# A change to a kernel

A Trainium2 kernel in raw Bass. Each change is traced through the code before it is run; then its result is given, and at the end why.

## The inputs

The reference program's inputs, by name, type and shape:

~~~text
L0_attn_x: float32 [2, 2048, 128]
L0_attn_Wq: float32 [128, 128]
L0_attn_Wk: float32 [128, 128]
L0_attn_Wv: float32 [128, 128]
L0_attn_Wo: float32 [128, 128]
L0_attn_delta: float32 [128]
L0_attn_G1: float32 [128, 64]
L0_attn_G2: float32 [64, 128]
L0_attn_norm_w: float32 [128]
L0_ffn_wqkv: float32 [2, 128, 1536]
L0_ffn_q_scale: float32 [2, 64]
L0_ffn_k_scale: float32 [2, 64]
L0_ffn_wo: float32 [2, 512, 128]
L0_ffn_ln_g: float32 [2, 128]
L0_ffn_ln_b: float32 [2, 128]
L0_ffn_w1: float32 [2, 128, 682]
L0_ffn_b1: float32 [2, 682]
L0_ffn_w2: float32 [2, 341, 128]
L0_ffn_b2: float32 [2, 128]
L0_c: float32 [2, 128]
L0_wmod: float32 [128, 768]
L1_attn_W_A: float32 [16, 128]
L1_attn_W_V: float32 [128, 128]
L1_attn_W_O: float32 [128, 128]
L1_attn_b_O: float32 [128]
L1_ffn_gate_w: float32 [16, 128]
L1_ffn_expert_w: float32 [16, 128, 128]
L1_ffn_expert_b: float32 [16, 128]
L1_c: float32 [2, 128]
L1_wmod: float32 [128, 768]
~~~

## The kernel

This version passes the check below. Parts that the changes do not touch are left out, as marked.

~~~python
from contextlib import ExitStack
from typing import Callable, NamedTuple
import concourse.bass as bass
import numpy as np
from concourse import mybir
F32 = mybir.dt.float32
BF16 = mybir.dt.bfloat16
U32 = mybir.dt.uint32
ALU = mybir.AluOpType
ACT = mybir.ActivationFunctionType
AX_X = mybir.AxisListType.X
P = 128
B, T, E = 2, 2048, 128
NT = T // P
TILES = B * NT
BANK = 512
LN_EPS = 1e-5
RING = 4
# ... lines 19 to 22 left out
MAX_EXP = float(np.exp(20.0))
MAX_SIG = 1e18
DEPTH, WH, WD, WIN = 2, 8, 64, 64
INNER = WH * WD
QK_SCALE = 8.0
NEG = -1e30
HID = int(E * 4 * 2 / 3)
HCH = [(0, 128), (128, 128), (256, HID - 256)]
CH, CD = 16, 8
NE = 16
class Steps:
    def __init__(self, sem, *names):
        self.sem, self.names, self.n = sem, names, 0
# ... lines 36 to 40 left out
    def at(self, name, i):
        if isinstance(i, int):
            i = min(i, TILES - 1)
        return (i + self.base + PRIMED) * len(self.names) + self.names.index(name) + 1
# ... lines 45 to 47 left out
def pipeline(eng, stages, n=TILES):
    lag = max(k for _, k in stages)
    start = -(-lag // RING) * RING
    for s in range(start):
        for f, k in stages:
            if 0 <= s - k:
                f(s - k, (s - k) % RING)
    with eng.Fori(0, (n - start) // RING) as j:
        for u in range(RING):
            for f, k in stages:
                f(j * RING + (start + u - k), (start + u - k) % RING)
    for s in range(n, n + lag):
        for f, k in stages:
            if s - k < n:
                f(s - k, (s - k) % RING)
# ... lines 63 to 66 left out
def row_tiles(ap):
    return ap.rearrange("b (n p) e -> p (b n) e", p=P)
class Core:
    def __init__(self, nc, ctx, inp):
        self.nc, self.ctx, self.inp = nc, ctx, inp
        self.psum = ctx.enter_context(nc.psum_tensor("psum", [P, 8, BANK], F32))
        self.bank = [self.psum[:, k, :] for k in range(8)]
        sb = self.sb(ctx)
# ... lines 75 to 80 stand in the diff
    def sb(self, ctx):
        return lambda name, shape, dt=F32: ctx.enter_context(self.nc.sbuf_tensor(name, shape, dt))
    def steps(self, ctx, name, *names):
        return Steps(ctx.enter_context(self.nc.semaphore(name)), *names)
    def sem(self, ctx, name):
        return ctx.enter_context(self.nc.semaphore(name))
SA, CA, GA, SB, CB, GB = range(6)
def setup(c, load_next):
    nc, inp = c.nc, c.inp
    with ExitStack() as ctx:
        sb = c.sb(ctx)
        cT = sb("cT", [P, 4])
        wmod = sb("wmod", [P, 2, 6 * E])
        ex = sb("ex", [P, 4])
        sig = sb("sig", [P, 4])
        silu = sb("silu", [P, 4])
        lhs = sb("silu_bc", [P, 4, P])
        sign = sb("sign", [P, 2, B, 2, E])
# ... lines 99 to 104 stand in the diff
        with nc.Block() as block:
            @block.sync
            def _(sp):
                for k, name in enumerate(("L0_c", "L1_c")):
                    sp.dma_start(cT[:, 2 * k:2 * k + 2], inp[name].rearrange("b e -> e b")).then_inc(loaded, 16)
                for k, name in enumerate(("L0_wmod", "L1_wmod")):
                    sp.dma_start(wmod[:, k, :], inp[name]).then_inc(loaded, 16)
                sp.dma_start(c.ident[:, :], inp["ident"]).then_inc(loaded, 16)
# ... lines 113 to 117 left out
                inverse(gp)
            @block.scalar
            def _(act):
                act.wait_ge(loaded, 16 * LOADS)
                nc.scalar.activation(ex[:, :], cT[:, :], ACT.Exp, scale=-1.0).then_inc(act_done, 1)
                flat = c.mod[:, :, :, :, :].rearrange("p k b m e -> p (k b) (m e)")
                for r in range(4):
                    act.wait_ge(pe_done, r + 1)
# ... lines 126 to 131 stand in the diff
                dve.wait_ge(act_done, 1)
                nc.vector.tensor_scalar(ex[:, :], ex[:, :], 1.0, None, ALU.add).then_inc(vec, 1)
                dve.wait_ge(vec, 2)
                nc.vector.reciprocal(sig[:, :], ex[:, :]).then_inc(vec, 1)
                dve.wait_ge(vec, 3)
                nc.vector.tensor_tensor(silu[:, :], cT[:, :], sig[:, :], ALU.mult).then_inc(vec, 1)
                dve.wait_ge(vec, 4)
# ... lines 139 to 145 stand in the diff
                    sg = sign[:, r // 2, r % 2, :, :]
                    nc.vector.tensor_scalar(sg, m[:, r, :, 2, :], 0.0, 2.0, ALU.is_ge, ALU.mult).then_inc(vec, 1)
                    mag = m[:, r, :, 2, :]
                    dve.wait_ge(vec, 5 + 5 * r + 2)
                    nc.vector.scalar_tensor_tensor(out=mag, in0=mag, scalar=-1.0, in1=mag, op0=ALU.mult,
                                                   op1=ALU.max).then_inc(vec, 1)
                    dve.wait_ge(vec, 5 + 5 * r + 3)
                    nc.vector.tensor_scalar(mag, mag, 0.25, None, ALU.max).then_inc(vec, 1)
                    dve.wait_ge(vec, 5 + 5 * r + 4)
                    nc.vector.scalar_tensor_tensor(out=m[:, r, :, 2, :], in0=sg, scalar=-1.0,
# ... lines 156 to 161 stand in the diff
                for r in range(4):
# ... lines 163 to 168 stand in the diff
    tmp = sb(f"{tag}_stats_tmp", [P, 3, TILES])
    vec = c.sem(ctx, f"{tag}_stats_vec")
    pool = c.sem(ctx, f"{tag}_stats_pool")
    n, step = TILES, 8
    def on_vector(dve):
        with dve.Fori(0, n // step) as j:
            for u in range(step):
                i = j * step + u
# ... lines 177 to 180 left out
        nc.vector.tensor_tensor(s, me, mo, ALU.add).then_inc(vec, 1)
        nc.vector.tensor_tensor(d, me, mo, ALU.subtract).then_inc(vec, 1)
        nc.vector.tensor_tensor(v, ve, vo, ALU.add).then_inc(vec, 1)
# ... lines 184 to 187 left out
        nc.vector.scalar_tensor_tensor(out=v, in0=d, scalar=E / 4.0, in1=v, op0=ALU.mult,
                                       op1=ALU.add).then_inc(vec, 1)
        dve.wait_ge(vec, n + 6)
        nc.vector.tensor_scalar(v, v, 1.0 / E, LN_EPS, ALU.mult, ALU.add).then_inc(vec, 1)
# ... lines 192 to 196 left out
def normalize(c, st, rows, i):
    c.nc.vector.tensor_scalar(rows, c.x[:, i, :], c.mean[:, bass.ds(i, 1)], c.rstd[:, bass.ds(i, 1)],
                              ALU.subtract, ALU.mult).then_inc(st("norm"), 1)
def modulate(c, eng, st, rows, i, block, shift, scale):
    b = i // NT
    eng.tensor_tensor(rows, rows, c.mod[:, block, b, scale, :], ALU.mult).then_inc(st("scaled"), 1)
    eng.wait_ge(st.sem, st.at("scaled", i))
    eng.tensor_tensor(rows, rows, c.mod[:, block, b, shift, :], ALU.add).then_inc(st("shifted"), 1)
def linear_attention(c):
    nc, inp, bk = c.nc, c.inp, c.bank
# ... lines 207 to 209 left out
    with ExitStack() as ctx:
        sb = c.sb(ctx)
# ... lines 212 to 214 left out
        wog = sb("la_wog", [P, B, E])
# ... lines 216 to 218 left out
        ones = sb("la_ones", [P, P])
        reset = sb("la_reset", [P, TILES])
        state = sb("la_state", [P, P])
        ring = lambda name, *shape: sb("la_" + name, [P, RING, *shape])
        rows, hT, v, g1T, y = (ring(n, P) for n in ("rows", "hT", "v", "g1T", "y"))
        ex = ring("ex", 2, P)
        ln = ring("ln", 2, P)
        sg = ring("sg", 2, P)
        kq = ring("kq", 2, P)
        cum = ring("cum", P)
        last = ring("last", 1)
        dist = ring("dist", NLEV, P)
        dec = ring("dec", NLEV + 1, P)
        qe, ke = ring("qe", NLEV, P), ring("ke", NLEV, P)
        dstart, dend = ring("dstart", P), ring("dend", P)
        qs, kend, kendT = ring("qs", P), ring("kend", P), ring("kendT", P)
        attn = ring("attn", GH, P)
        eg, lg, sgate = ring("eg", E), ring("lg", E), ring("sgate", E)
        og, osq, oT = ring("og", E), ring("osq", E), ring("oT", E)
        ms, rr = ring("ms", GH), ring("rr", GH)
        loaded, pre = c.sem(ctx, "la_loaded"), c.sem(ctx, "la_pre")
        st = lambda name, *names: c.steps(ctx, "la_" + name, *names)
        v_norm, g_norm = st("v_norm", "norm"), st("g_norm", "scaled", "shifted")
        p_h, a_h = st("p_h", "hT"), st("a_h", "hT")
# ... lines 243 to 262 left out
        every = [v_norm, g_norm, p_h, a_h, p_proj, a_proj, v_clip, a_sig, v_kq, g_dist, a_dec, v_qk, g_qk, p_att,
# ... lines 264 to 289 left out
        with nc.Block() as block:
            @block.vector
            def _(dve):
                def norm(i, u):
                    dve.wait_ge(p_h.sem, p_h.at("hT", i - RING))
                    normalize(c, v_norm, rows[:, u, :], i)
                def clip(k, name, bound):
                    def f(i, u):
                        dve.wait_ge(a_proj.sem, a_proj.at(name, i))
                        nc.vector.tensor_scalar_min(ex[:, u, k, :], ex[:, u, k, :], bound).then_inc(v_clip(name), 1)
# ... lines 300 to 313 left out
                def scaled(i, u):
# ... lines 315 to 320 left out
                    def f(i, u):
                        dve.wait_ge(p_att.sem, p_att.at(level_step[k], i))
                        if k:
                            dve.wait_ge(v_att.sem, v_att.at(f"m{k - 1}", i))
                        dve.nop(nofuse=True)
                        nc.vector.copy_predicated(attn[:, u, :, :], rows_bc(masks[:, k, :], GH), level[k])\
                          .then_inc(v_att(f"m{k}"), 1)
# ... lines 328 to 346 left out
                def residual(i, u):
# ... lines 348 to 355 left out
            def _(gp):
# ... lines 357 to 385 left out
                def shift(i, u):
                    gp.wait_ge(v_norm.sem, v_norm.at("norm", i))
                    modulate(c, nc.gpsimd, g_norm, rows[:, u, :], i, 0, SA, CA)
                pipeline(gp, [(inverse_rms, 7), (ends, 4), (distances, 3), (shift, 0)])
            @block.scalar
            def _(act):
                def kend_rows(i, u):
                    act.wait_ge(p_att.sem, p_att.at("gate", i))
                    nc.scalar.activation(kendT[:, u, :], tr[:, 0:P], ACT.Copy).then_inc(a_kend("kendT"), 1)
# ... lines 395 to 402 left out
                def o_columns(i, u):
                    act.wait_ge(p_oT.sem, p_oT.at("oT", i))
                    nc.scalar.activation(oT[:, u, :], tr[:, P:2 * P], ACT.Copy).then_inc(a_oT("oT"), 1)
                def decays(i, u):
                    act.wait_ge(v_kq.sem, v_kq.at("last", i))
                    nc.scalar.activation(dstart[:, u, :], cum[:, u, :], ACT.Exp, scale=-1.0,
                                         bias=reset[:, bass.ds(i, 1)]).then_inc(a_dec("start"), 1)
# ... lines 410 to 418 left out
                def projections(i, u):
# ... lines 420 to 425 left out
                    nc.scalar.activation(y[:, u, :], proj[:, P:2 * P], ACT.Copy).then_inc(a_proj("y"), 1)
                    nc.scalar.activation(v[:, u, :], proj[:, 2 * P:3 * P], ACT.Copy).then_inc(a_proj("v"), 1)
                    nc.scalar.activation(g1T[0:GD, u, :], proj[0:GD, 3 * P:4 * P], ACT.Copy)\
                      .then_inc(a_proj("g1"), 1)
                def sigmoids(i, u):
                    act.wait_ge(v_clip.sem, v_clip.at("exy", i))
                    nc.scalar.activation(ln[:, u, :, :], ex[:, u, :, :], ACT.Ln, bias=1.0).then_inc(a_sig("ln"), 1)
                    act.wait_ge(a_sig.sem, a_sig.at("ln", i))
                    nc.scalar.activation(sg[:, u, :, :], ln[:, u, :, :], ACT.Exp, scale=-1.0).then_inc(a_sig("sg"), 1)
                def gate(i, u):
                    act.wait_ge(v_att.sem, v_att.at("clip", i))
                    nc.scalar.activation(lg[:, u, :], eg[:, u, :], ACT.Ln, bias=1.0).then_inc(a_gate("ln"), 1)
                    act.wait_ge(a_gate.sem, a_gate.at("ln", i))
                    nc.scalar.activation(sgate[:, u, :], lg[:, u, :], ACT.Exp, scale=-1.0).then_inc(a_gate("sg"), 1)
                def h_columns(i, u):
                    act.wait_ge(p_h.sem, p_h.at("hT", i))
                    nc.scalar.activation(hT[:, u, :], small[:, 0:P], ACT.Copy).then_inc(a_h("hT"), 1)
# ... lines 443 to 446 left out
            def _(pe):
# ... lines 448 to 481 left out
                def project(i, u):
                    pe.wait_ge(a_h.sem, a_h.at("hT", i))
# ... lines 484 to 496 left out
                def h_turn(i, u):
                    pe.wait_ge(g_norm.sem, g_norm.at("shifted", i))
                    pe.wait_ge(a_h.sem, a_h.at("hT", i - 1))
                    nc.tensor.transpose(small[:, 0:P], rows[:, u, :], c.ident[:, :]).then_inc(p_h("hT"), 1)
                pipeline(pe, [(project, 2), (h_turn, 1), (output, 6), (o_turn, 7), (o_project, 7), (scores, 5)])
def start_layers(c, y, phases):
    nc = c.nc
    with ExitStack() as ctx:
        normed = c.sem(ctx, "sl_normed")
        statistics, inverse = row_statistics(c, ctx, "sl")
        shifted = [c.sem(ctx, f"sl_shifted{b}") for b in range(B)]
        def modulate_batch(eng, b):
            t = y[:, b * NT:b * NT + NT, :]
            eng.tensor_tensor(t, t, rows_bc(c.mod[:, 0, b, CB, :], NT), ALU.mult).then_inc(shifted[b], 1)
            eng.wait_ge(shifted[b], 1)
            eng.tensor_tensor(t, t, rows_bc(c.mod[:, 0, b, SB, :], NT), ALU.add).then_inc(shifted[b], 1)
            eng.wait_ge(shifted[b], 2)
# ... lines 514 to 527 left out
        with nc.Block() as block:
# ... lines 529 to 542 left out
            def _(gp):
                gp.wait_ge(normed, NT)
                modulate_batch(nc.gpsimd, 1)
def end_layers(c, y):
    nc = c.nc
    with ExitStack() as ctx:
        done = c.sem(ctx, "el_done")
        with nc.Block() as block:
            @block.vector
            def _(dve):
                for b in range(B):
# ... lines 554 to 557 left out
                    nc.vector.tensor_tensor(c.x[:, t, :], c.x[:, t, :], y[:, t, :], ALU.add).then_inc(done, 1)
# ... lines 559 to 565 left out
def windowed_attention(c, y, ctx):
    nc, inp, bk = c.nc, c.inp, c.bank
    sb = c.sb(ctx)
# ... lines 569 to 573 left out
    bias = sb("wa_bias", [P, 2, P], BF16)
    identb = sb("wa_identb", [P, P], BF16)
    keep = sb("wa_keep", [P, TILES + 1])
    ring = lambda name, *shape: sb("wa_" + name, [P, RING, *shape])
    rows, hT = ring("rows", E), ring("hT", P + 1)
# ... lines 579 to 592 left out
    st = lambda name, *names: c.steps(ctx, "wa_" + name, *names)
    g_stage = st("g_stage", "rows")
    p_h, a_h = st("p_h", "hT"), st("a_h", "lo", "hi", "carry")
# ... lines 596 to 604 left out
    v_max = st("v_max", "m0", "nb0", "m1", "nb1")
    a_exp = st("a_exp", *[f"e{h}" for h in (*range(0, WH, 2), *range(1, WH, 2))])
# ... lines 607 to 611 left out
    every = [v_vlo, g_stage, p_h, a_h, p_qkv, a_sq, v_rot, v_ss, g_rot, v_scale, p_turn, a_turn, p_sim, v_max, a_exp,
# ... lines 613 to 642 left out
    def run(l, meanwhile):
# ... lines 644 to 647 left out
        with nc.Block() as block:
# ... lines 649 to 655 left out
                    gp.wait_ge(p_h.sem, p_h.at("hT", i - RING))
                    gp.nop(nofuse=True)
                    nc.gpsimd.tensor_copy(rows[:, u, :], y[:, i, :]).then_inc(g_stage("rows"), 1)
# ... lines 659 to 676 left out
            def _(dve):
# ... lines 678 to 691 left out
                    dve.wait_ge(v_ss.sem, v_ss.at("sum", i))
# ... lines 693 to 697 left out
                def scale(i, u):
# ... lines 699 to 723 left out
                def residual(i, u):
# ... lines 725 to 735 left out
            def _(act):
# ... lines 737 to 748 left out
                def turned(name, dst):
                    def f(i, u):
                        act.wait_ge(p_turn.sem, p_turn.at(name, i))
                        nc.scalar.activation(dst[:, u % 2, :, :].rearrange("p c t -> p (c t)"), turn_bank, ACT.Copy)\
                          .then_inc(a_turn(name), 1)
                        if name == "kT":
                            blocks = turn_bank.rearrange("p (c t) -> p c t", t=P)
                            nc.scalar.activation(kbT[:, u % 2, :, 0:WIN], blocks[:, :, 0:WIN], ACT.Copy)\
                              .then_inc(a_turn("kfT"), 1)
                            nc.scalar.activation(kbT[:, (u + 1) % 2, :, WIN:P], blocks[:, :, WIN:P], ACT.Copy,
                                                 scale=keep[:, bass.ds(i + 1, 1)]).then_inc(a_turn("kbT"), 1)
# ... lines 760 to 765 left out
                def h_columns(i, u):
                    h = E // 2
                    act.wait_ge(p_h.sem, p_h.at("hT", i))
# ... lines 769 to 771 left out
                    nc.scalar.activation(hT[h:P, u, 0:1], hT[h:P, (u - 1) % RING, P:P + 1], ACT.Copy,
                                         scale=keep[h:P, bass.ds(i, 1)]).then_inc(a_h("carry"), 1)
                def exps(r):
                    def f(i, u):
                        act.wait_ge(v_max.sem, v_max.at(f"nb{r}", i))
                        for h in range(r, WH, 2):
                            k = h // 2
                            nc.scalar.activation(pr[:, u % 2, h, :], (even, odd)[r][:, P * k:P * k + P], ACT.Exp,
                                                 bias=nb[:, u, h:h + 1], scale=rq[:, u, h:h + 1],
                                                 accum_out=rs[:, u, h:h + 1]).then_inc(a_exp(f"e{h}"), 1)
# ... lines 782 to 786 left out
            def _(pe):
# ... lines 788 to 820 left out
                def turn_p(r):
                    name, bank = (("even", even), ("odd", odd))[r]
                    def f(i, u):
                        pe.wait_ge(a_exp.sem, a_exp.at(f"e{WH - 2 + r}", i))
                        for k in range(WH // 2):
                            m = nc.tensor.transpose(bank[:, P * k:P * k + P], pr[:, u % 2, 2 * k + r, :],
                                                    c.ident[:, :])
                        m.then_inc(p_pT(name), 1)
# ... lines 829 to 846 left out
                def turn_h(i, u):
                    pe.wait_ge(g_stage.sem, g_stage.at("rows", i))
                    pe.wait_ge(v_y.sem, v_y.at("y", i - 8))
                    pe.wait_ge(a_h.sem, a_h.at("carry", i - 1))
                    nc.tensor.transpose(hw_bank[:, 0:P], rows[:, u, :], c.ident[:, :]).then_inc(p_h("hT"), 1)
# ... lines 852 to 871 left out
def gated_mlp(c, y, ctx):
    nc, inp, bk = c.nc, c.inp, c.bank
    sb = c.sb(ctx)
# ... lines 875 to 879 left out
    ring = lambda name, *shape: sb("ml_" + name, [P, RING, *shape])
    rows, hT, hn, hnT = ring("rows", E), ring("hT", P + 1), ring("hn", E), ring("hnT", P)
# ... lines 882 to 884 left out
    st = lambda name, *names: c.steps(ctx, "ml_" + name, *names)
    g_stage = st("g_stage", "rows")
    p_h, a_h = st("p_h", "hT"), st("a_h", "lo", "hi", "carry")
# ... lines 888 to 892 left out
    p_up = st("p_up", "g", "a")
# ... lines 894 to 896 left out
    every = [g_stage, p_h, a_h, p_back, v_ln, g_ln, v_hn, p_hn, a_hn, p_up, a_gelu, v_mul, p_down, v_y]
# ... lines 898 to 921 left out
        eng.nop(nofuse=True)
    def run(l, meanwhile):
        for s in every:
            s.base = l * TILES
        h_bank, back_bank, hn_bank, g_bank, a_bank, y_bank = bk[0:6]
        with nc.Block() as block:
# ... lines 928 to 931 left out
            def _(gp):
                def stage(i, u):
                    gp.wait_ge(p_h.sem, p_h.at("hT", i - RING))
                    gp.nop(nofuse=True)
                    nc.gpsimd.tensor_copy(rows[:, u, :], y[:, i, :]).then_inc(g_stage("rows"), 1)
# ... lines 937 to 942 left out
            def _(dve):
# ... lines 944 to 956 left out
                def multiply(i, u):
                    dve.wait_ge(p_up.sem, p_up.at("a", i))
                    for k, (_, w) in enumerate(HCH):
                        dve.wait_ge(a_gelu.sem, a_gelu.at(f"g{k}", i))
                        nc.vector.scalar_tensor_tensor(out=mT[0:w, u, k, :], in0=a_bank[0:w, P * k:P * k + P],
                                                       scalar=b1[0:w, 0, k:k + 1], in1=gl[0:w, u, k, :],
                                                       op0=ALU.add, op1=ALU.mult).then_inc(v_mul(f"m{k}"), 1)
                def residual(i, u):
                    dve.wait_ge(p_down.sem, p_down.at("y", i))
                    nc.vector.tensor_tensor(y[:, i, :], y[:, i, :], y_bank[:, 0:E], ALU.add).then_inc(v_y("y"), 1)
# ... lines 967 to 969 left out
            def _(act):
                def h_columns(i, u):
                    h = E // 2
                    act.wait_ge(p_h.sem, p_h.at("hT", i))
                    nc.scalar.activation(hT[0:h, u, 0:P], h_bank[0:h, 0:P], ACT.Copy).then_inc(a_h("lo"), 1)
                    nc.scalar.activation(hT[h:P, u, 1:P + 1], h_bank[h:P, 0:P], ACT.Copy).then_inc(a_h("hi"), 1)
                    act.wait_ge(a_h.sem, a_h.at("hi", i - 1))
                    nc.scalar.activation(hT[h:P, u, 0:1], hT[h:P, (u - 1) % RING, P:P + 1], ACT.Copy,
                                         scale=keep[h:P, bass.ds(i, 1)]).then_inc(a_h("carry"), 1)
                def hn_columns(i, u):
                    act.wait_ge(p_hn.sem, p_hn.at("hnT", i))
                    nc.scalar.activation(hnT[:, u, :], hn_bank[:, 0:P], ACT.Identity, scale=lng[:, 0:1],
                                         bias=lng[:, 1:2]).then_inc(a_hn("hnT"), 1)
                def gelu(i, u):
                    act.wait_ge(p_up.sem, p_up.at("g", i))
                    for k, (_, w) in enumerate(HCH):
                        nc.scalar.activation(gl[0:w, u, k, :], g_bank[0:w, P * k:P * k + P], ACT.Gelu,
                                             bias=b1[0:w, 1, k:k + 1]).then_inc(a_gelu(f"g{k}"), 1)
# ... lines 988 to 991 left out
            def _(pe):
# ... lines 993 to 1004 left out
                def turn_back(i, u):
                    pe.wait_ge(a_h.sem, a_h.at("carry", i))
                    pe.wait_ge(v_hn.sem, v_hn.at("hn", i - 1))
                    nc.tensor.transpose(back_bank[:, 0:P], hT[:, u, 0:P], c.ident[:, :]).then_inc(p_back("h"), 1)
                def turn_h(i, u):
                    pe.wait_ge(g_stage.sem, g_stage.at("rows", i))
                    pe.wait_ge(a_h.sem, a_h.at("carry", i - 1))
                    nc.tensor.transpose(h_bank[:, 0:P], rows[:, u, :], c.ident[:, :]).then_inc(p_h("hT"), 1)
                def up(i, u):
                    pe.wait_ge(a_hn.sem, a_hn.at("hnT", i))
                    for name, bank, off in (("g", g_bank, HID), ("a", a_bank, 0)):
# ... lines 1016 to 1022 left out
                        m.then_inc(p_up(name), 1)
# ... lines 1024 to 1026 left out
def causal_convolution(c):
    nc, inp, bk = c.nc, c.inp, c.bank
    PAIRS = B * CH
    with ExitStack() as ctx:
        sb = c.sb(ctx)
# ... lines 1032 to 1038 left out
        zmax, zneg, zsum, zrec = (sb(f"cv_{n}", [CH, B]) for n in ("zmax", "zneg", "zsum", "zrec"))
        vall, oall = sb("cv_v", [P, B, 2, NT, E]), sb("cv_o", [P, TILES, E])
        ring = lambda name, *shape: sb("cv_" + name, [P, RING, *shape])
        rows, hT, orow, oT = (ring(n, w) for n, w in (("rows", P), ("hT", 2 * P), ("orow", P), ("oT", P)))
# ... lines 1043 to 1047 left out
        st = lambda name, *names: c.steps(ctx, "cv_" + name, *names)
        v_norm, g_norm = st("v_norm", "norm"), st("g_norm", "scaled", "shifted")
        p_h, a_h = st("p_h", "hT"), st("a_h", "hT")
# ... lines 1051 to 1055 left out
        toep_in = [c.sem(ctx, f"cv_toep_in{u}") for u in range(RING)]
# ... lines 1057 to 1089 left out
        with nc.Block() as block:
            @block.vector
            def _(dve):
                def norm(i, u):
                    dve.wait_ge(p_h.sem, p_h.at("hT", i - RING))
# ... lines 1095 to 1097 left out
            def _(gp):
                def shift(i, u):
                    gp.wait_ge(v_norm.sem, v_norm.at("norm", i))
                    modulate(c, nc.gpsimd, g_norm, rows[:, u, :], i, 1, SA, CA)
                pipeline(gp, [(shift, 0)])
            @block.tensor
            def _(pe):
                def turn_h(i, u):
                    pe.wait_ge(g_norm.sem, g_norm.at("shifted", i))
                    pe.wait_ge(a_h.sem, a_h.at("hT", i - 2))
                    nc.tensor.transpose(bk[u % 2][:, 0:P], rows[:, u, :], c.ident[:, :])
                    nc.tensor.matmul(bk[u % 2][:, P:2 * P], rows[:, u, :], flip[:, :], start=True, stop=True)\
                      .then_inc(p_h("hT"), 1)
                def project(i, u):
                    pe.wait_ge(a_h.sem, a_h.at("hT", i))
# ... lines 1113 to 1119 left out
            def _(act):
                def h_columns(i, u):
                    act.wait_ge(p_h.sem, p_h.at("hT", i))
                    nc.scalar.activation(hT[:, u, :], bk[u % 2][:, 0:2 * P], ACT.Copy).then_inc(a_h("hT"), 1)
                def outputs(i, u):
                    act.wait_ge(p_zv.sem, p_zv.at("v", i))
                    zflat = zs[:, :, :].rearrange("h b t -> h (b t)")
                    nc.scalar.activation(zflat[:, bass.ds(i * P, P)], bk[2 + u % 2][0:CH, 0:P], ACT.Copy,
                                         scale=float(CD ** -0.5)).then_inc(a_zv("z"), 1)
# ... lines 1129 to 1132 left out
        with nc.Block() as block:
            @block.scalar
            def _(act):
                for b in range(B):
                    act.wait_ge(vec, 2 * b + 2)
                    nc.scalar.activation(zs[:, b, :], zs[:, b, :], ACT.Exp, bias=zneg[:, b:b + 1],
                                         accum_out=zsum[:, b:b + 1]).then_inc(expo, 1)
            @block.sync
            def _(sp):
                def fetch(s, u):
                    sp.wait_ge(p_conv.sem, p_conv.at("o", s - RING))
# ... lines 1144 to 1146 left out
                for b in range(B):
                    sp.wait_ge(vec, 2 * B + 2 * b + 2)
                    sp.dma_start(zpad[b * CH:b * CH + CH, P:P + T], zs[:, b, :]).then_inc(spread, 16)
                sp.wait_ge(spread, 16 * (B + 1))
                pipeline(sp, [(fetch, 0)], n=PAIRS)
                sp.nop(nofuse=True)
            @block.tensor
            def _(pe):
                def convolve(s, u):
                    pe.wait_ge(toep_in[u], (s // RING) * 16 + 16)
# ... lines 1157 to 1159 left out
                    for m in range(NT):
                        v = vflat[:, bass.ds(b * (2 * NT) + (NT - m), NT), bass.ds(h * CD, CD)]
                        mm = nc.tensor.matmul(bk[u % 2][:, 0:P].rearrange("p (n d) -> p n d", d=CD),
                                              toep[:, u, P * m:P * m + P], v, start=m == 0, stop=m == NT - 1)
                    mm.then_inc(p_conv("o"), 1)
                pipeline(pe, [(convolve, 0)], n=PAIRS)
            @block.vector
            def _(dve):
                def keep(s, u):
                    dve.wait_ge(p_conv.sem, p_conv.at("o", s))
                    b, h = s // CH, s % CH
                    nc.vector.tensor_copy(oall[:, bass.ds(b * NT, NT), bass.ds(h * CD, CD)],
                                          bk[u % 2][:, 0:P].rearrange("p (n d) -> p n d", d=CD))\
                      .then_inc(v_conv("o"), 1)
                for b in range(B):
                    nc.vector.tensor_reduce(zmax[:, b:b + 1], zs[:, b, :], AX_X, ALU.max).then_inc(vec, 1)
                    dve.wait_ge(vec, 2 * b + 1)
                    nc.vector.tensor_scalar(zneg[:, b:b + 1], zmax[:, b:b + 1], -1.0, None, ALU.mult)\
                      .then_inc(vec, 1)
                for b in range(B):
                    dve.wait_ge(expo, b + 1)
                    nc.vector.reciprocal(zrec[:, b:b + 1], zsum[:, b:b + 1]).then_inc(vec, 1)
                    dve.wait_ge(vec, 2 * B + 2 * b + 1)
                    nc.vector.tensor_scalar(zs[:, b, :], zs[:, b, :], zrec[:, b:b + 1], None, ALU.mult)\
                      .then_inc(vec, 1)
                pipeline(dve, [(keep, 0)], n=PAIRS)
        with nc.Block() as block:
            @block.gpsimd
            def _(gp):
                def stage(i, u):
                    gp.wait_ge(p_oT.sem, p_oT.at("oT", i - RING))
                    gp.nop(nofuse=True)
                    nc.gpsimd.tensor_copy(orow[:, u, :], oall[:, i, :]).then_inc(g_o("rows"), 1)
                pipeline(gp, [(stage, 0)])
            @block.tensor
            def _(pe):
                def turn_o(i, u):
                    pe.wait_ge(g_o.sem, g_o.at("rows", i))
                    pe.wait_ge(a_oT.sem, a_oT.at("oT", i - 2))
                    nc.tensor.transpose(bk[u % 2][:, 0:P], orow[:, u, :], c.ident[:, :]).then_inc(p_oT("oT"), 1)
                def project(i, u):
                    pe.wait_ge(a_oT.sem, a_oT.at("oT", i))
                    pe.wait_ge(v_x.sem, v_x.at("x", i - 2))
                    nc.tensor.matmul(bk[2 + u % 2][:, 0:P], oT[:, u, :], wog[:, i // NT, :], start=True, stop=True)\
                      .then_inc(p_wo("wo"), 1)
                pipeline(pe, [(turn_o, 0), (project, 1)])
            @block.scalar
            def _(act):
                def o_columns(i, u):
                    act.wait_ge(p_oT.sem, p_oT.at("oT", i))
                    nc.scalar.activation(oT[:, u, :], bk[u % 2][:, 0:P], ACT.Copy).then_inc(a_oT("oT"), 1)
                pipeline(act, [(o_columns, 0)])
            @block.vector
            def _(dve):
                def residual(i, u):
                    x = c.x[:, i, :]
                    nc.vector.tensor_tensor(x, x, bog[:, i // NT, :], ALU.add).then_inc(v_x("bias"), 1)
                    dve.wait_ge(v_x.sem, v_x.at("bias", i))
                    dve.wait_ge(p_wo.sem, p_wo.at("wo", i))
                    nc.vector.tensor_tensor(x, x, bk[2 + u % 2][:, 0:P], ALU.add).then_inc(v_x("x"), 1)
                pipeline(dve, [(residual, 1)])
def experts(c, out_ap):
    nc, inp, bk = c.nc, c.inp, c.bank
    with ExitStack() as ctx:
        sb = c.sb(ctx)
        w_in = sb("ex_w_in", [P, NE, E])
        wT = sb("ex_wT", [P, NE * E])
# ... lines 1227 to 1254 stand in the diff
            def _(sp):
                sp.dma_start(w_in[...], inp["L1_ffn_expert_w"].rearrange("e d h -> d e h")).then_inc(loaded, 16)
                sp.dma_start(gate_in[...], inp["L1_ffn_gate_w"]).then_inc(loaded, 16)
# ... lines 1258 to 1270 stand in the diff
                statistics(dve)
                dve.wait_ge(loaded, 64)
                src = b_in[...]
                for k in range(3):
                    nc.vector.tensor_copy(b_parts[:, k, :], src).then_inc(pre, 1)
                    if k < 2:
                        dve.wait_ge(pre, 2 * k + 1)
                        nc.vector.tensor_tensor(b_rest[:, k, :], src, b_parts[:, k, :], ALU.subtract)\
# ... lines 1279 to 1282 left out
            def _(pe):
                pe.wait_ge(loaded, 64)
                for e in range(NE):
# ... lines 1286 to 1288 left out
                nc.tensor.transpose(bk[4][:, 0:NE], gate_in[...], c.ident[0:NE, 0:NE]).then_inc(turned, 1)
            @block.scalar
            def _(act):
                for k in range(NE // 4):
                    act.wait_ge(turned, k + 1)
                    nc.scalar.activation(wT[:, BANK * k:BANK * k + BANK], bk[k], ACT.Copy).then_inc(copied, 1)
                act.wait_ge(turned, NE // 4 + 1)
                nc.scalar.activation(gateT[...], bk[4][:, 0:NE], ACT.Copy).then_inc(copied, 1)
        h_bank, gate_bank = bk[6], bk[7]
        with nc.Block() as block:
            @block.vector
            def _(dve):
# ... lines 1301 to 1372 stand in the diff
                      .then_inc(g_out("gated"), 1)
# ... lines 1374 to 1389 stand in the diff
                    readers = [(v_relu, "y0"), (a_relu, "e7"), (a_relu, "e11"), (a_relu, "e15")]
                    for k, (reader, name) in enumerate(readers):
                        pe.wait_ge(reader.sem, reader.at(name, i - 1))
                        brow = b_rows[:, 4 * k:4 * k + 4, :].rearrange("p e f -> p (e f)")
                        nc.tensor.matmul(bk[k], ones[:, :], brow, start=True, stop=False)
                        nc.tensor.matmul(bk[k], hT[:, u, :], wT[:, BANK * k:BANK * k + BANK], start=False,
                                         stop=True).then_inc(p_up(f"bank{k}"), 1)
                pipeline(pe, [(turn_h, 1), (gate, 2), (up, 3)])
            @block.scalar
# ... lines 1399 to 1411 stand in the diff
                        nc.scalar.activation(yw[:, u % 2, e, :], bk[e // 4][:, P * (e % 4):P * (e % 4) + P], ACT.Relu,
                                             scale=w[:, u, e:e + 1]).then_inc(a_relu(f"e{e}"), 1)
                nc.scalar.preload_act_table_set("natural_log_exp_and_others")
                pipeline(act, [(relu, 4), (h_columns, 1), (gate_exp, 2)])
            @block.sync
            def _(sp):
                def write(i, u):
                    sp.wait_ge(g_out.sem, g_out.at("x", i))
# ... lines 1420 to 1423 left out
                sp.nop(nofuse=True)
def adaln_program(nc, inp, out):
    with ExitStack() as ctx:
        ctx.enter_context(nc.allow_non_contiguous_dma(reason="weight vectors as columns"))
        c = Core(nc, ctx, inp)
        linear_attention(c)
        with ExitStack() as scope:
# ... lines 1431 to 1434 left out
            def load_next(sp, l):
                attn.load_layer(sp, (l + 1) % DEPTH)
                attn.wait_layer(sp, l + 1)
                sp.nop(nofuse=True)
# ... lines 1439 to 1446 left out
def shape_constants():
# ... lines 1448 to 1454 left out
    reset[:, ::NT] = -200.0
    keep = np.ones((P, TILES + 1), np.float32)
    keep[:, ::NT] = 0.0
    q, k = np.arange(WIN)[:, None], np.arange(WIN)[None, :]
    own, before, none = np.where(k <= q, 0.0, NEG), np.where(k >= q, 0.0, NEG), np.full((WIN, WIN), NEG)
    tile = np.block([[own, before], [before, own]])
    first = np.block([[own, none], [before, own]])
    bias = np.stack([first, tile], 1).astype(np.float32)
    f32 = np.float32
    half = np.arange(0, WD, 2, dtype=f32)
    t = np.arange(T, dtype=f32)
    freq = t[:, None] * (f32(1) / np.power(f32(10000), half / f32(WD)))[None, :]
    base = ((half + f32(0.4 * WD)) / f32(1.4 * WD)).astype(np.float64)
    scale = base[None, :] ** ((t - T // 2) / f32(WIN // 2))[:, None].astype(np.float64)
    cos, sin = np.cos(freq.astype(np.float64)), np.sin(freq.astype(np.float64))
    tabs = [np.concatenate(p, 1) for p in ((cos * scale, cos * scale), (-sin * scale, sin * scale),
                                           (cos / scale, cos / scale), (-sin / scale, sin / scale))]
    rot = np.stack(tabs).astype(f32).reshape(4, NT, P, WD).transpose(2, 0, 1, 3)
    eye = np.eye(P, dtype=f32)
    return {"ident": eye, "level_masks": masks, "batch_reset": reset,
            "batch_keep": keep, "window_bias": bias, "rotations": rot, "flip": np.ascontiguousarray(eye[::-1]),
            "expert_numbers": np.tile(np.arange(NE, dtype=f32), (P, 1))}
# ... lines 1477 to 1494 left out
~~~

## The check

Each version is built for the chip and then run in the instruction-level simulator with its race detector on. The run must end, and the outputs must be finite and agree with the reference within bounds. A version can fail by a data race, a semaphore race, a deadlock, NaN or inf, wrong values, a read of memory that it has not written, or a refusal by the build. The simulator fills memory that was never written with NaN and refuses most reads of bytes that still belong to an earlier tile.

## Change 1, to the kernel above

~~~diff
--- before.py
+++ after.py
@@ -75,6 +75,7 @@
         self.x = sb("x_rows", [P, TILES, E])
         self.ident = sb("ident", [P, P])
         self.mod = sb("mod", [P, 2, B, 6, E])
+        self.mod_cols = sb("mod_cols", [P, 2, 6, B])
         self.mean = sb("mean", [P, TILES])
         self.rstd = sb("rstd", [P, TILES])
         self.minus_half = sb("minus_half", [P, TILES])
@@ -99,6 +100,7 @@
         loaded, x_loaded = c.sem(ctx, "setup_loaded"), c.sem(ctx, "setup_x_loaded")
         act_done = c.sem(ctx, "setup_act")
         vec = c.sem(ctx, "setup_vec")
+        cols = c.sem(ctx, "setup_cols")
         pe_done = c.sem(ctx, "setup_pe")
         statistics, inverse = row_statistics(c, ctx, "setup")
         LOADS = 5
@@ -126,6 +128,9 @@
                     for h, (lo, hi) in enumerate(((0, 512), (512, 768))):
                         nc.scalar.activation(flat[:, r, lo:hi], c.bank[2 * r + h][:, 0:hi - lo], ACT.Copy)\
                           .then_inc(act_done, 1)
+                act.wait_ge(pe_done, 5)
+                nc.scalar.activation(c.mod_cols[...].rearrange("p k m b -> p (k m b)"), c.bank[7][:, 256:256 + 24],
+                                     ACT.Copy).then_inc(act_done, 1)
             @block.vector
             def _(dve):
                 nc.vector.memset(c.minus_half[:, :], -0.5).then_inc(vec, 1)
@@ -139,7 +144,10 @@
                 nc.vector.tensor_copy(lhs[:, :, :], cols_bc(silu[:, :], P)).then_inc(vec, 1)
                 dve.wait_ge(x_loaded, 16)
                 statistics(dve)
-                dve.wait_ge(act_done, 9)
+                dve.wait_ge(act_done, 10)
+                for m in (CA, CB):
+                    nc.vector.tensor_scalar(c.mod_cols[:, :, m, :], c.mod_cols[:, :, m, :], 1.0, None, ALU.add)\
+                      .then_inc(cols, 1)
                 m = c.mod[:, :, :, :, :].rearrange("p k b (s m) e -> p (k b) s m e", s=2)
                 for r in range(4):
                     nc.vector.tensor_scalar(m[:, r, :, 1, :], m[:, r, :, 1, :], 1.0, None, ALU.add).then_inc(vec, 1)
@@ -156,6 +164,7 @@
                                                    in1=m[:, r, :, 2, :], op0=ALU.add,
                                                    op1=ALU.mult).then_inc(vec, 1)
                 dve.wait_ge(vec, 25)
+                dve.wait_ge(cols, 2)
             @block.tensor
             def _(pe):
                 pe.wait_ge(vec, 5)
@@ -163,6 +172,13 @@
                     nc.tensor.matmul(c.bank[2 * r][:, :], lhs[:, r, :], wmod[:, r // 2, 0:512], start=True, stop=True)
                     nc.tensor.matmul(c.bank[2 * r + 1][:, 0:256], lhs[:, r, :], wmod[:, r // 2, 512:768],
                                      start=True, stop=True).then_inc(pe_done, 1)
+                pe.wait_ge(act_done, 9)
+                for k in range(2):
+                    for m in range(6):
+                        at = 256 + (6 * k + m) * B
+                        mm = nc.tensor.matmul(c.bank[7][:, at:at + B], wmod[:, k, m * E:m * E + E],
+                                              silu[:, 2 * k:2 * k + B], start=True, stop=True)
+                mm.then_inc(pe_done, 1)
 def row_statistics(c, ctx, tag):
     nc, sb = c.nc, c.sb(ctx)
     st = sb(f"{tag}_stats", [P, TILES, 6])
@@ -1227,28 +1243,29 @@
         gate_in, gateT = sb("ex_gate_in", [NE, E]), sb("ex_gateT", [P, NE])
         b_in, b_rest = sb("ex_b_in", [NE, E]), sb("ex_b_rest", [NE, 2, E])
         b_parts = sb("ex_b_parts", [NE, 3, E], BF16)
-        b_rows = sb("ex_b_rows", [3, NE, E], BF16)
-        ones = sb("ex_ones", [3, P], BF16)
+        b_rows = sb("ex_b_rows", [P, NE, E], BF16)
+        ones = sb("ex_ones", [P, P], BF16)
         iota = sb("ex_iota", [P, NE])
         ring = lambda name, *shape: sb("ex_" + name, [P, RING, *shape])
         rows, hT, total = ring("rows", P), ring("hT", P), ring("total", P)
-        zmax, zneg, zsum, zrec = (ring(n, 1) for n in ("zmax", "zneg", "zsum", "zrec"))
-        prob, top, topf, sel, w = ring("prob", NE), ring("top", 8), ring("topf", 8), ring("sel", NE), ring("w", NE)
+        zneg, zsum, zrec = (ring(n, 1) for n in ("zneg", "zsum", "zrec"))
+        prob, top, topf, sel, w = ring("prob", NE), ring("top", 8), ring("topf", 2), ring("sel", NE), ring("w", NE)
         topi = ctx.enter_context(nc.sbuf_tensor("ex_topi", [P, RING, 8], U32))
         yw = sb("ex_yw", [P, 2, NE, E])
         loaded, turned, pre = c.sem(ctx, "ex_loaded"), c.sem(ctx, "ex_turned"), c.sem(ctx, "ex_pre")
+        filled = c.sem(ctx, "ex_filled")
         copied, moved, stored = c.sem(ctx, "ex_copied"), c.sem(ctx, "ex_moved"), c.sem(ctx, "ex_stored")
         st = lambda name, *names: c.steps(ctx, "ex_" + name, *names)
-        v_norm, g_norm = st("v_norm", "norm"), st("g_norm", "scaled", "shifted")
+        v_norm = st("v_norm", "norm")
         p_h, a_h = st("p_h", "hT"), st("a_h", "hT")
         p_gate = st("p_gate", "logits")
-        v_max, a_exp = st("v_max", "max", "neg"), st("a_exp", "exp")
-        v_top = st("v_top", "rec", "prob", "top", "idx", "float", "first", "both", "w")
+        v_top = st("v_top", "top", "idx", "neg", "float", "first", "both")
+        a_exp = st("a_exp", "exp")
+        v_w = st("v_w", "rec", "w")
         p_up = st("p_up", *[f"bank{k}" for k in range(4)])
         v_relu, a_relu = st("v_relu", "y0"), st("a_relu", *[f"e{e}" for e in range(NE // 4, NE)])
-        v_out, g_out = st("v_out", "low", "sum"), st("g_out", "gated", "x")
-        every = [v_norm, p_h, a_h, p_gate, v_max, a_exp, v_top, p_up, v_relu, a_relu, v_out, g_norm,
-                 g_out]
+        v_out, g_out = st("v_out", "s8", "s4", "s2", "sum"), st("g_out", "gated", "x")
+        every = [v_norm, p_h, a_h, p_gate, a_exp, v_top, v_w, p_up, v_relu, a_relu, v_out, g_out]
         statistics, inverse = row_statistics(c, ctx, "ex")
         with nc.Block() as block:
             @block.sync
@@ -1258,13 +1275,17 @@
                 sp.dma_start(b_in[...], inp["L1_ffn_expert_b"]).then_inc(loaded, 16)
                 sp.dma_start(iota[...], inp["expert_numbers"]).then_inc(loaded, 16)
                 sp.wait_ge(pre, 5)
+                sp.wait_ge(filled, 2)
                 for k in range(3):
                     sp.dma_start(b_rows[k:k + 1, :, :], b_parts[:, k, :]).then_inc(moved, 16)
                 sp.wait_ge(moved, 48)
             @block.gpsimd
             def _(gp):
                 prime(gp, every)
-                nc.gpsimd.memset(ones[...], 1.0)
+                nc.gpsimd.memset(ones[...], 0.0).then_inc(filled, 1)
+                nc.gpsimd.memset(b_rows[...], 0.0).then_inc(filled, 1)
+                gp.wait_ge(filled, 2)
+                nc.gpsimd.memset(ones[0:3, :], 1.0).then_inc(filled, 1)
                 inverse(gp)
             @block.vector
             def _(dve):
@@ -1301,72 +1322,68 @@
                 def norm(i, u):
                     dve.wait_ge(p_h.sem, p_h.at("hT", i - RING))
                     normalize(c, v_norm, rows[:, u, :], i)
-                def gate_max(i, u):
+                def largest(i, u):
                     dve.wait_ge(p_gate.sem, p_gate.at("logits", i))
-                    nc.vector.tensor_reduce(zmax[:, u, :], gate_bank[:, 0:NE], AX_X, ALU.max)\
-                      .then_inc(v_max("max"), 1)
+                    dve.nop(nofuse=True)
+                    nc.vector.max(top[:, u, :], gate_bank[:, 0:NE]).then_inc(v_top("top"), 1)
+                def top_indices(i, u):
+                    dve.wait_ge(v_top.sem, v_top.at("top", i))
+                    dve.nop(nofuse=True)
+                    nc.vector.max_index(topi[:, u, :], top[:, u, :], gate_bank[:, 0:NE]).then_inc(v_top("idx"), 1)
                 def gate_neg(i, u):
-                    dve.wait_ge(v_max.sem, v_max.at("max", i))
-                    nc.vector.tensor_scalar(zneg[:, u, :], zmax[:, u, :], -1.0, None, ALU.mult)\
-                      .then_inc(v_max("neg"), 1)
-                def after(name, i):
-                    dve.wait_ge(v_top.sem, v_top.at(name, i))
-                def reciprocal(i, u):
-                    dve.wait_ge(a_exp.sem, a_exp.at("exp", i))
-                    nc.vector.reciprocal(zrec[:, u, :], zsum[:, u, :]).then_inc(v_top("rec"), 1)
-                def softmax(i, u):
-                    after("rec", i)
-                    nc.vector.tensor_scalar(prob[:, u, :], prob[:, u, :], zrec[:, u, :], None, ALU.mult)\
-                      .then_inc(v_top("prob"), 1)
-                def top_values(i, u):
-                    after("prob", i)
-                    dve.nop(nofuse=True)
-                    nc.vector.max(top[:, u, :], prob[:, u, :]).then_inc(v_top("top"), 1)
-                def top_indices(i, u):
-                    after("top", i)
-                    dve.nop(nofuse=True)
-                    nc.vector.max_index(topi[:, u, :], top[:, u, :], prob[:, u, :]).then_inc(v_top("idx"), 1)
+                    nc.vector.tensor_scalar(zneg[:, u, :], top[:, u, 0:1], -1.0, None, ALU.mult)\
+                      .then_inc(v_top("neg"), 1)
                 def indices_float(i, u):
-                    after("idx", i)
-                    nc.vector.tensor_copy(topf[:, u, :], topi[:, u, :]).then_inc(v_top("float"), 1)
+                    dve.wait_ge(v_top.sem, v_top.at("idx", i))
+                    nc.vector.tensor_copy(topf[:, u, :], topi[:, u, 0:2]).then_inc(v_top("float"), 1)
                 def is_first(i, u):
-                    after("float", i)
+                    dve.wait_ge(v_top.sem, v_top.at("float", i))
                     nc.vector.tensor_scalar(sel[:, u, :], iota[:, :], topf[:, u, 0:1], None, ALU.is_equal)\
                       .then_inc(v_top("first"), 1)
                 def is_either(i, u):
-                    after("first", i)
+                    dve.wait_ge(v_top.sem, v_top.at("first", i))
                     nc.vector.scalar_tensor_tensor(out=sel[:, u, :], in0=iota[:, :], scalar=topf[:, u, 1:2],
                                                    in1=sel[:, u, :], op0=ALU.is_equal, op1=ALU.add)\
                       .then_inc(v_top("both"), 1)
+                def reciprocal(i, u):
+                    dve.wait_ge(a_exp.sem, a_exp.at("exp", i))
+                    nc.vector.reciprocal(zrec[:, u, :], zsum[:, u, :]).then_inc(v_w("rec"), 1)
                 def chosen_weights(i, u):
-                    after("both", i)
-                    nc.vector.tensor_tensor(w[:, u, :], prob[:, u, :], sel[:, u, :], ALU.mult)\
-                      .then_inc(v_top("w"), 1)
+                    dve.wait_ge(v_w.sem, v_w.at("rec", i))
+                    dve.wait_ge(v_top.sem, v_top.at("both", i))
+                    nc.vector.scalar_tensor_tensor(out=w[:, u, :], in0=prob[:, u, :], scalar=zrec[:, u, :],
+                                                   in1=sel[:, u, :], op0=ALU.mult, op1=ALU.mult)\
+                      .then_inc(v_w("w"), 1)
                 def relu(i, u):
-                    dve.wait_ge(v_top.sem, v_top.at("w", i))
+                    dve.wait_ge(v_w.sem, v_w.at("w", i))
                     dve.wait_ge(v_out.sem, v_out.at("sum", i - 2))
                     dve.wait_ge(p_up.sem, p_up.at("bank0", i))
                     n = NE // 4
                     nc.vector.scalar_tensor_tensor(
                         out=yw[:, u % 2, 0:n, :], in0=bk[0].rearrange("p (e f) -> p e f", f=E), scalar=0.0,
                         in1=cols_bc(w[:, u, 0:n], E), op0=ALU.max, op1=ALU.mult).then_inc(v_relu("y0"), 1)
-                def total_of(half):
-                    f = slice(half * (E // 2), half * (E // 2) + E // 2)
-                    return lambda i, u: sum_of(i, u, half, f)
-                def sum_of(i, u, half, f):
-                    dve.wait_ge(a_relu.sem, a_relu.at(f"e{NE - 1}", i))
-                    dve.wait_ge(v_relu.sem, v_relu.at("y0", i))
-                    dve.wait_ge(g_out.sem, g_out.at("x", i - RING))
-                    nc.vector.tensor_reduce(total[:, u, f], yw[:, u % 2, :, f].rearrange("p e f -> p f e"), AX_X,
-                                            ALU.add).then_inc(v_out(("low", "sum")[half]), 1)
-                pipeline(dve, [(relu, 4), (reciprocal, 3), (norm, 0), (softmax, 3), (gate_max, 2), (top_values, 3),
-                               (gate_neg, 2), (top_indices, 3), (total_of(0), 5), (indices_float, 3),
-                               (total_of(1), 5), (is_first, 3), (is_either, 3), (chosen_weights, 3)])
+                def halves(name, n, before):
+                    def f(i, u):
+                        if before is None:
+                            dve.wait_ge(a_relu.sem, a_relu.at(f"e{NE - 1}", i))
+                            dve.wait_ge(v_relu.sem, v_relu.at("y0", i))
+                        else:
+                            dve.wait_ge(v_out.sem, v_out.at(before, i))
+                        y = yw[:, u % 2, :, :]
+                        if n > 1:
+                            nc.vector.tensor_tensor(y[:, 0:n, :], y[:, 0:n, :], y[:, n:2 * n, :], ALU.add)\
+                              .then_inc(v_out(name), 1)
+                        else:
+                            dve.wait_ge(g_out.sem, g_out.at("x", i - RING))
+                            nc.vector.tensor_tensor(total[:, u, :], y[:, 0, :], y[:, 1, :], ALU.add)\
+                              .then_inc(v_out(name), 1)
+                    return f
+                pipeline(dve, [(relu, 4), (reciprocal, 3), (norm, 0), (chosen_weights, 3), (largest, 2),
+                               (top_indices, 2), (gate_neg, 2), (halves("s8", 8, None), 5),
+                               (halves("s4", 4, "s8"), 5), (indices_float, 2), (is_first, 2),
+                               (halves("s2", 2, "s4"), 5), (is_either, 2), (halves("sum", 1, "s2"), 5)])
             @block.gpsimd
             def _(gp):
-                def shift(i, u):
-                    gp.wait_ge(v_norm.sem, v_norm.at("norm", i))
-                    modulate(c, nc.gpsimd, g_norm, rows[:, u, :], i, 1, SB, CB)
                 def residual(i, u):
                     gp.wait_ge(v_out.sem, v_out.at("sum", i))
                     nc.gpsimd.tensor_tensor(total[:, u, :], total[:, u, :], c.mod[:, 1, i // NT, GB, :], ALU.mult)\
@@ -1374,16 +1391,17 @@
                     gp.wait_ge(g_out.sem, g_out.at("gated", i))
                     nc.gpsimd.tensor_tensor(c.x[:, i, :], c.x[:, i, :], total[:, u, :], ALU.add)\
                       .then_inc(g_out("x"), 1)
-                pipeline(gp, [(shift, 0), (residual, 5)])
+                pipeline(gp, [(residual, 5)])
             @block.tensor
             def _(pe):
                 def turn_h(i, u):
-                    pe.wait_ge(g_norm.sem, g_norm.at("shifted", i))
+                    pe.wait_ge(v_norm.sem, v_norm.at("norm", i))
                     pe.wait_ge(a_h.sem, a_h.at("hT", i - 1))
                     nc.tensor.transpose(h_bank[:, 0:P], rows[:, u, :], c.ident[:, :]).then_inc(p_h("hT"), 1)
                 def gate(i, u):
                     pe.wait_ge(a_h.sem, a_h.at("hT", i))
                     pe.wait_ge(a_exp.sem, a_exp.at("exp", i - 1))
+                    pe.wait_ge(v_top.sem, v_top.at("idx", i - 1))
                     nc.tensor.matmul(gate_bank[:, 0:NE], hT[:, u, :], gateT[:, :], start=True, stop=True)\
                       .then_inc(p_gate("logits"), 1)
                 def up(i, u):
@@ -1399,13 +1417,15 @@
             def _(act):
                 def h_columns(i, u):
                     act.wait_ge(p_h.sem, p_h.at("hT", i))
-                    nc.scalar.activation(hT[:, u, :], h_bank[:, 0:P], ACT.Copy).then_inc(a_h("hT"), 1)
+                    nc.scalar.activation(hT[:, u, :], h_bank[:, 0:P], ACT.Identity,
+                                         scale=c.mod_cols[:, 1, CB, bass.ds(i // NT, 1)],
+                                         bias=c.mod_cols[:, 1, SB, bass.ds(i // NT, 1)]).then_inc(a_h("hT"), 1)
                 def gate_exp(i, u):
-                    act.wait_ge(v_max.sem, v_max.at("neg", i))
+                    act.wait_ge(v_top.sem, v_top.at("neg", i))
                     nc.scalar.activation(prob[:, u, :], gate_bank[:, 0:NE], ACT.Exp, bias=zneg[:, u, :],
                                          accum_out=zsum[:, u, :]).then_inc(a_exp("exp"), 1)
                 def relu(i, u):
-                    act.wait_ge(v_top.sem, v_top.at("w", i))
+                    act.wait_ge(v_w.sem, v_w.at("w", i))
                     act.wait_ge(v_out.sem, v_out.at("sum", i - 2))
                     for e in range(NE // 4, NE):
                         act.wait_ge(p_up.sem, p_up.at(f"bank{e // 4}", i))
~~~

### Trace

1. Hunks in order. `Core` gains `mod_cols` [P,2,6,B], 96 bytes per partition. Setup gains semaphore `cols`; ACT gains a copy out of `bank[7][:, 256:280]`; DVE waits `act_done` 10 and adds 1 in `mod_cols` at CA and CB; PE gains 12 matmuls after `act_done` 9. In experts, `b_rows` and `ones` span P partitions and are zero filled under `filled`. `zmax`, `v_max`, `g_norm` and the gpsimd `shift` go; `v_top` is renamed, `v_w` is new, and `v_out` has four steps. Top-2 now reads `gate_bank`. The reduction becomes four adds. `h_columns` applies scale and bias. PE `turn_h` and `gate` have new waits.

2. Setup counts. `act_done`: Exp gives 1, then four rounds of two copies give 9. PE `act.wait`-side gate is `pe.wait_ge(act_done, 9)`, so no ACT copy is reading bank 7 (r=3, h=1, columns 0:256) when the new matmuls write it. `pe_done` is 4 after the r loop and 5 from the last new matmul. ACT waits 5 and then raises 10; DVE waits 10. Is there a cycle? ACT's first nine increments need only `pe_done` 1 to 4, issued before PE's new wait, so there is none. Matmuls complete in program order, as the Trainium skill's TensorE page states, so one increment on the last of twelve is enough.

3. Does `start=True` in one bank twelve times spoil earlier columns? The PSUM page says it clears bits and not data, and no group here adds to an earlier one. Each matmul overwrites its own two columns. Columns 0:256 are already copied out.

4. Contents. `at = 256 + (6*k + m)*B`; k=0,m=0 gives 256, and k=1,m=5 gives 278:280. The view `p k m b -> p (k m b)` has 24 columns in the same order. The product is wmod[d,k,mE+p] times silu[d,2k+b], which is the transpose of `mod`, whose row r is k*2+b. `silu` is complete at `vec` 4, and PE waits 5. The +1 for m = CA=1 and CB=4 matches `s=2` groups at index 1. The old code has no other term for SB or CB. `cols` counts two, and DVE waits 2. The two writes touch disjoint columns.

5. Fills. gpsimd raises `filled` to 1 and 2, waits 2, then writes 1.0 in `ones[0:3, :]`, so overlapping writes are ordered by a wait. SP waits `filled` 2 before writing `b_rows[k:k+1]`, so zeros cannot land over data. Value 2 can be reached only by the two zero fills, since the third memset is behind gp's own wait. PE reads both in the later block. Partitions 3 to 127 contribute 0 times 0, so the bias sum keeps its value. The third fill is not waited on by name; `inverse(gp)` follows it, and its lines are left out. It stands in the same place as the earlier single memset, ahead of a block end and, in the pipeline, a long chain before `up(0)`.

6. Step names against issue order on DVE. Stage list: relu 4, reciprocal 3, norm 0, chosen_weights 3, largest 2, top_indices 2, gate_neg 2, s8 5, s4 5, float 2, first 2, s2 5, both 2, sum 5. For `v_top` this gives top, idx, neg, float, first, both, all of one tile: it matches the constructor. `v_w` gives rec, w. `v_out` gives s8, s4, s2, sum. `every` holds all twelve remaining semaphores, including `v_w`, so priming covers negative tiles.

7. Read-after-write on DVE. `top_indices` waits "top". `gate_neg` has no wait of its own, but follows that same wait in the queue, so `top` is complete. float waits idx, first waits float, both waits first, and chosen waits rec and both. s4 waits s8, s2 waits s4, sum waits s2. All close.

8. Bank 7 in experts: can DVE and ACT, or PE, meet there? `gate_exp` waits "neg", step 3 of six, issued after idx (step 2), so DVE reads of `gate_bank` are finished. `gate(i)` waits `a_exp` exp(i-1) and `v_top` idx(i-1), covering both readers. max and max_index each have one PSUM stream of 16 values; the page permits VectorE reads there and exempts the MATCH_VALUE_LOAD pair.

9. Does the new order deadlock? DVE step s=10: relu(6) needs w(6), sum(4) (both step 9) and bank0(6), at PE step 9. PE step 9: turn_h(8) needs norm(8), gate(7) needs exp(6) and idx(6) from DVE step 8, up(6) needs y0(5) from DVE step 9 and e15(5) from ACT step 9. ACT step 9 begins with relu(5): w(5) at DVE step 8, sum(3) at step 8, bank3(5) at PE step 8. Then reciprocal(7) needs exp(7), ACT step 9, needing neg(7), DVE step 9. largest(8) needs logits(8), PE step 10: norm(9), a_h(8), exp(7), idx(7); none lies in DVE step 10. s8(5) needs e15(5), ACT step 9. Nothing points forward.

10. First and last trips. Step 2: largest(0) needs `gate(0)`, whose waits on tile -1 are primed. At step 5, s8(0) needs ACT relu(0), which waits sum(-2), primed. In the drain, s=36 runs only lag-5 stages: s8(31) to sum(31), waiting e15(31), which ACT issues at step 35. Each is satisfied.

11. Slot reuse. `prob[i]` overwrites tile i-4: DVE relu(i-4) waited for w(i-4) at step i, before neg(i) at step i+2. `w[i]` at step i+3 follows s8(i-3), which waited e15(i-3) at step i+2, so ACT relu(i-4) is done. `yw` halves: both relus wait sum(i-2), and the adds touch slot u%2 = i%2. `total` waits x(i-4). `sel` and `topf` stay on DVE, and there chosen_weights(i-4) waited for both(i-4) and relu(i-4) for w(i-4), ahead of float(i) and first(i) at step i+2.

12. Sum: 16 to 8 to 4 to 2 to 1 covers experts 0:8 with 8:16, then 4:8, 2:4 and 1, each once. Is top-2 on logits the same as on probabilities? exp is increasing and `top[0:1]` is the maximum, so zneg and indices agree. w = prob·zrec·sel equals the old product.

13. `h_columns`: after the transpose a partition is a feature, so `mod_cols[:, 1, CB, b]` and SB as [P,1] operands are right for block 1. i//NT runs 0 for tiles 0 to 15 and 1 for 16 to 31. Identity is named by the ScalarE page as filler in every table set. With `shift` gone, `turn_h` waits norm directly and `norm` still waits p_h(i-4). gpsimd `residual(i)` writes x[i] only after sum(i), well after norm(i).

14. Weighing. No fault was found. The riskiest new access is DVE's max and max_index on `gate_bank` beside ACT and PE, closed by the "neg" step behind "idx" and by `pe.wait_ge(v_top.sem, v_top.at("idx", i - 1))`. What remains is the unseen tail of `inverse` and builder rules on operands. The forecast is a pass.

Verdict before the run: it passes the check (chance of passing: 88 in 100).

### Result

The version passed the check. It also gave the right result on a Trainium2 chip.

## Why change 1 passed

A near version failed with a data race:

~~~text
PsumBankConflict: PSUM bank conflict (core 0): Activation READ(psum) and the earlier DVE READ(psum) both use PSUM bank 7, partitions 0-31, and nothing orders them: the earlier instruction is DVE instruction #2690 and engine Activation is only synchronized with DVE instructions through #2689.
Prior Instruction I-11669 : DVE MaxIndex out=[dt.uint32@ex_topi_set:[[32, 128], [1, 8]]] in=[dt.float32@ex_top_set:[[32, 128], [1, 8]], dt.float32@psum_set+3584:[[4096, 128], [1, 16]]]  update:S[ex_v_top]++1
[cut]
~~~

From that version to this one:

~~~diff
--- before.py
+++ after.py
@@ -1260,5 +1260,5 @@
         p_h, a_h = st("p_h", "hT"), st("a_h", "hT")
         p_gate = st("p_gate", "logits")
-        v_top = st("v_top", "top", "neg", "idx", "float", "first", "both")
+        v_top = st("v_top", "top", "idx", "neg", "float", "first", "both")
         a_exp = st("a_exp", "exp")
         v_w = st("v_w", "rec", "w")
@@ -1327,11 +1327,11 @@
                     dve.nop(nofuse=True)
                     nc.vector.max(top[:, u, :], gate_bank[:, 0:NE]).then_inc(v_top("top"), 1)
+                def top_indices(i, u):
+                    dve.wait_ge(v_top.sem, v_top.at("top", i))
+                    dve.nop(nofuse=True)
+                    nc.vector.max_index(topi[:, u, :], top[:, u, :], gate_bank[:, 0:NE]).then_inc(v_top("idx"), 1)
                 def gate_neg(i, u):
-                    dve.wait_ge(v_top.sem, v_top.at("top", i))
                     nc.vector.tensor_scalar(zneg[:, u, :], top[:, u, 0:1], -1.0, None, ALU.mult)\
                       .then_inc(v_top("neg"), 1)
-                def top_indices(i, u):
-                    dve.nop(nofuse=True)
-                    nc.vector.max_index(topi[:, u, :], top[:, u, :], gate_bank[:, 0:NE]).then_inc(v_top("idx"), 1)
                 def indices_float(i, u):
                     dve.wait_ge(v_top.sem, v_top.at("idx", i))
@@ -1380,5 +1380,5 @@
                     return f
                 pipeline(dve, [(relu, 4), (reciprocal, 3), (norm, 0), (chosen_weights, 3), (largest, 2),
-                               (halves("s8", 8, None), 5), (gate_neg, 2), (top_indices, 2),
+                               (top_indices, 2), (gate_neg, 2), (halves("s8", 8, None), 5),
                                (halves("s4", 4, "s8"), 5), (indices_float, 2), (is_first, 2),
                                (halves("s2", 2, "s4"), 5), (is_either, 2), (halves("sum", 1, "s2"), 5)])
~~~

The place most easily broken is PSUM bank 7. `largest` and `top_indices` read `gate_bank` on DVE, and ACT's `gate_exp` reads it too. The Trainium skill's PSUM page counts two engines reading one bank and quadrant at once as a collision, reads against reads included, so reading the same data does not excuse the overlap.

What holds is `st("v_top", "top", "idx", "neg", ...)` with `(top_indices, 2), (gate_neg, 2)`. `gate_exp` waits `v_top.at("neg", i)`, the third increment of the tile, and the max_index increment comes before it. In the other direction, `pe.wait_ge(v_top.sem, v_top.at("idx", i - 1))` and the wait on `a_exp` keep the next logits out of the bank until both readers are done.

The near version named the steps "top", "neg", "idx" and ran `gate_neg` first. Its `gate_exp` waited only for the second increment, so max_index was still unordered. The message says so: `Activation READ(psum)` against DVE instruction #2690, `MaxIndex`, updating `ex_v_top`, with Activation synchronized only through #2689, likely `gate_neg`. The moved wait on "top" now stands before max_index and, in queue order, still covers `gate_neg`.

The trace in hindsight. The forecast was right. Step 8 decided it: `gate_exp` waits "neg", "step 3 of six, issued after idx (step 2)", and PE waits for both readers. Issue order alone would not be enough; the count of three increments carries it, with the names laid out in step 6. Step 5 left `inverse(gp)` open and step 10 relied on priming whose lines are left out. The pass settles both for this program, and also the doubt over operand rules in step 14; the chip gave the right result too.

To carry over. When a second engine begins to read a PSUM bank that another engine already reads, check that the semaphore value it waits for covers the other engine's last read of that bank, by its own count or through another engine's wait, not merely the result it needs.
